# A change to a kernel

A Trainium2 kernel in raw Bass. Each change is traced through the code before it is run; then its result is given, and at the end why.

## The inputs

The reference program's inputs, by name, type and shape:

~~~text
r_bottom_output: float32 [512, 128]
ids: int32 [512, 26]
tbl_0: float32 [1250, 128]
tbl_1: float32 [12500, 128]
tbl_2: float32 [1000, 128]
tbl_3: float32 [1250, 128]
tbl_4: float32 [1000, 128]
tbl_5: float32 [1250, 128]
tbl_6: float32 [1000, 128]
tbl_7: float32 [125000, 128]
tbl_8: float32 [1000, 128]
tbl_9: float32 [1000, 128]
tbl_10: float32 [1250, 128]
tbl_11: float32 [12500, 128]
tbl_12: float32 [12500, 128]
tbl_13: float32 [1000, 128]
tbl_14: float32 [1250, 128]
tbl_15: float32 [12500, 128]
tbl_16: float32 [1250, 128]
tbl_17: float32 [1000, 128]
tbl_18: float32 [12500, 128]
tbl_19: float32 [1000, 128]
tbl_20: float32 [12500, 128]
tbl_21: float32 [12500, 128]
tbl_22: float32 [1000, 128]
tbl_23: float32 [12500, 128]
tbl_24: float32 [1000, 128]
tbl_25: float32 [1000, 128]
W_top1: float32 [479, 512]
b_top1: float32 [512]
W_top2: float32 [512, 256]
b_top2: float32 [256]
W_top3: float32 [256, 1]
~~~

## The kernel

This version passes the check below.

~~~python
from contextlib import ExitStack
import concourse.bass as bass
from concourse import mybir
ALU = mybir.AluOpType
ACT = mybir.ActivationFunctionType
F32 = mybir.dt.float32
I32 = mybir.dt.int32
P = 128
Q = 32
TABLES = 26
F = TABLES + 1
HALF = F // 2
PAIRS = HALF * F
CH = 3
KP = PAIRS // CH
BLK = P // Q
GRP = 4
BANK = 512
def pair_order():
    rows = []
    for step in range(1, HALF + 1):
        for f in range(F):
            lo, hi = sorted((f, (f + step) % F))
            rows.append(lo * F - lo * (lo + 1) // 2 + hi - lo - 1)
    return rows
def dlrm(nc, bottom, ids, tables, w_pairs, w_bottom, b1, w2, b2, w3, out):
    B, D = bottom.shape
    N1 = w_pairs.shape[1]
    N2 = w2.shape[1]
    T = B // P
    K2 = N1 // P
    GROUPS = [range(f, min(f + GRP, F)) for f in range(0, F, GRP)]
    NG = len(GROUPS)
    QB = Q // 2
    with ExitStack() as ctx:
        def sb(name, shape, dt=F32):
            return ctx.enter_context(nc.sbuf_tensor(name, shape, dt))
        def ps(name, shape):
            return ctx.enter_context(nc.psum_tensor(name, shape, F32))
        def sem(name):
            return ctx.enter_context(nc.semaphore(name))
        idx = sb("idx", [P, T, TABLES], I32)
        rows = sb("rows", [P, T, F, D])
        ident = sb("ident", [P, P])
        emb = sb("emb", [P, T, P * F + 8])
        gram = sb("gram", [P, 2, F + HALF, Q])
        pairs = sb("pairs", [P, 2, PAIRS])
        zt = sb("zt", [P, 2, CH, P])
        h1 = sb("h1", [P, 2, N1])
        h1t = sb("h1t", [P, 2, K2, P])
        h2 = sb("h2", [P, 2, N2])
        prod = sb("prod", [P, 2, N2])
        y = sb("y", [P, T])
        w1s = sb("w1s", [P, CH + 1, N1])
        w2s = sb("w2s", [P, K2, N2])
        w3s = sb("w3s", [P, N2])
        b2s = sb("b2s", [1, N2])
        ones = sb("ones", [1, P])
        psT = [ps(f"psT{i}", [P, BANK]) for i in range(2)]
        psG = ps("psG", [P, 2, BANK])
        psA = ps("psA", [P, BANK])
        psB = ps("psB", [P, BANK])
        ids_in = sem("ids_in")
        bottom_in = sem("bottom_in")
        w1_in = sem("w1_in")
        w2_in = sem("w2_in")
        w3_in = sem("w3_in")
        rows_in = [[sem(f"rows_in_{t}_{g}") for g in range(NG)] for t in range(T)]
        ident_zero = sem("ident_zero")
        ident_ok = sem("ident_ok")
        pads_ok = sem("pads_ok")
        turned = sem("turned")
        emb_ok = sem("emb_ok")
        gram_ok = sem("gram_ok")
        gram_out = sem("gram_out")
        wrap_ok = sem("wrap_ok")
        pairs_ok = sem("pairs_ok")
        zt_ps = sem("zt_ps")
        zt_ok = sem("zt_ok")
        h1_ps = sem("h1_ps")
        h1_ok = sem("h1_ok")
        h1t_ps = sem("h1t_ps")
        h1t_ok = sem("h1t_ok")
        h2_ps = sem("h2_ps")
        h2_ok = sem("h2_ok")
        y_ok = sem("y_ok")
        y_out = sem("y_out")
        block = ctx.enter_context(nc.Block())
        @block.sync
        def _(sp):
            sp.dma_start(idx[:], ids.rearrange("(t p) f -> p t f", p=P)).then_inc(ids_in, 16)
            sp.dma_start(rows[:, :, 0, :], bottom.rearrange("(t p) d -> p t d", p=P)).then_inc(bottom_in, 16)
            sp.dma_start(w1s[0:KP, 0:CH, :], w_pairs.rearrange("(c k) n -> k c n", k=KP)).then_inc(w1_in, 16)
            sp.dma_start(w1s[:, CH, :], w_bottom).then_inc(w1_in, 16)
            sp.dma_start(w1s[KP:KP + 1, 0, :], b1.rearrange("(a n) -> a n", a=1)).then_inc(w1_in, 16)
            sp.dma_start(w2s[:], w2.rearrange("(c k) n -> k c n", k=P)).then_inc(w2_in, 16)
            sp.dma_start(b2s[:], b2.rearrange("(a n) -> a n", a=1)).then_inc(w2_in, 16)
            sp.dma_start(w3s[:], w3.rearrange("n a -> a n").to_broadcast((P, N2))).then_inc(w3_in, 16)
            for t in range(T):
                sp.wait_ge(y_ok, t + 1)
                sp.dma_start(out[t * P:(t + 1) * P, :], y[:, t:t + 1]).then_inc(y_out, 16)
            sp.wait_ge(y_out, 16 * T)
        @block.gpsimd
        def _(pool):
            nc.gpsimd.memset(ident[:], 0.0).then_inc(ident_zero, 1)
            pool.wait_ge(ident_zero, 1)
            nc.gpsimd.affine_select(out=ident[:], in_=ident[:], compare_op=ALU.not_equal, fill=1.0, base=0,
                                    pattern=[[-1, P]], channel_multiplier=1).then_inc(ident_ok, 1)
            pool.wait_ge(ids_in, 16)
            for t in range(T):
                for g, group in enumerate(GROUPS):
                    for f in group:
                        if f:
                            nc.gpsimd.indirect_dma_start(
                                rows[:, t, f, :], None, tables[f - 1],
                                bass.IndirectOffsetOnAxis(idx[:, t, f - 1:f], 0)).then_inc(rows_in[t][g], 16)
        @block.tensor
        def _(pe):
            def turn(t, g):
                n = t * NG + g
                if g == 0:
                    pe.wait_ge(bottom_in, 16)
                pe.wait_ge(rows_in[t][g], 16 * len([f for f in GROUPS[g] if f]))
                if n >= 2:
                    pe.wait_ge(emb_ok, n - 1)
                for i, f in enumerate(GROUPS[g]):
                    last = nc.tensor.transpose(psT[n % 2][:, i * P:(i + 1) * P], rows[:, t, f, :], ident[:])
                last.then_inc(turned, 1)
            def products(t):
                pe.wait_ge(emb_ok, NG * (t + 1))
                if t == 0:
                    pe.wait_ge(pads_ok, 1)
                else:
                    pe.wait_ge(gram_out, t)
                for q in range(Q):
                    for j in range(BLK):
                        at = (Q * j + q) * F
                        last = nc.tensor.matmul(
                            psG[Q * j:Q * j + Q, q // QB, (q % QB) * F:(q % QB + 1) * F],
                            emb[:, t, at:at + Q], emb[:, t, at:at + F], start=True, stop=True)
                last.then_inc(gram_ok, 1)
            def turn_pairs(t):
                pe.wait_ge(pairs_ok, t + 1)
                if t >= 1:
                    pe.wait_ge(h1t_ok, t)
                for m in range(CH):
                    last = nc.tensor.transpose(psA[0:KP, m * P:(m + 1) * P],
                                               pairs[:, t % 2, m * KP:(m + 1) * KP], ident[:])
                last.then_inc(zt_ps, 1)
            def layer1(t):
                pe.wait_ge(zt_ok, t + 1)
                if t == 0:
                    pe.wait_ge(w1_in, 48)
                else:
                    pe.wait_ge(h2_ok, t)
                bot = emb[:, t, 0:P * F].rearrange("p (b f) -> p f b", f=F)[:, 0, :]
                nc.tensor.matmul(psB[:], bot, w1s[:, CH, :], start=True, stop=False)
                for m in range(CH):
                    k = KP + (m == 0)
                    last = nc.tensor.matmul(psB[:], zt[0:k, t % 2, m, :], w1s[0:k, m, :],
                                            start=False, stop=(m == CH - 1))
                last.then_inc(h1_ps, 1)
            def turn_h1(t):
                pe.wait_ge(h1_ok, t + 1)
                for c in range(K2):
                    last = nc.tensor.transpose(psA[:, c * P:(c + 1) * P], h1[:, t % 2, c * P:(c + 1) * P], ident[:])
                last.then_inc(h1t_ps, 1)
            def layer2(t):
                pe.wait_ge(h1t_ok, t + 1)
                if t == 0:
                    pe.wait_ge(w2_in, 32)
                for c in range(K2):
                    nc.tensor.matmul(psB[:, 0:N2], h1t[:, t % 2, c, :], w2s[:, c, :], start=(c == 0), stop=False)
                nc.tensor.matmul(psB[:, 0:N2], ones[:], b2s[:], start=False, stop=True).then_inc(h2_ps, 1)
            pe.wait_ge(ident_ok, 1)
            for g in range(NG):
                turn(0, g)
            for t in range(T):
                products(t)
                stages = [turn_pairs, layer1, turn_h1, layer2]
                if t + 1 < T:
                    for g in range(NG):
                        turn(t + 1, g)
                        if g < len(stages):
                            stages[g](t)
                else:
                    for stage in stages:
                        stage(t)
        @block.scalar
        def _(act):
            def copy_emb(t, g):
                n = t * NG + g
                act.wait_ge(turned, n + 1)
                group = GROUPS[g]
                dst = emb[:, t, 0:P * F].rearrange("p (b f) -> p f b", f=F)[:, group[0]:group[-1] + 1, :]
                src = psT[n % 2][:, 0:len(group) * P].rearrange("p (f b) -> p f b", b=P)
                nc.scalar.activation(dst, src, ACT.Copy).then_inc(emb_ok, 1)
            def relu1(t):
                act.wait_ge(h1_ps, t + 1)
                if t >= 2:
                    act.wait_ge(h1t_ps, t - 1)
                nc.scalar.activation(h1[:, t % 2, :], psB[:], ACT.Relu).then_inc(h1_ok, 1)
            def relu2(t):
                act.wait_ge(h2_ps, t + 1)
                if t >= 2:
                    act.wait_ge(y_ok, t - 1)
                nc.scalar.activation(h2[:, t % 2, :], psB[:, 0:N2], ACT.Relu).then_inc(h2_ok, 1)
            for g in range(NG):
                copy_emb(0, g)
            for t in range(T):
                after = {1: relu1, 3: relu2}
                for g in range(NG):
                    if t + 1 < T:
                        copy_emb(t + 1, g)
                    if g in after:
                        after[g](t)
        @block.vector
        def _(dve):
            nc.vector.memset(ones[:], 1.0)
            nc.vector.memset(zt[:], 1.0)
            nc.vector.memset(emb[:, :, P * F:P * F + 8], 0.0).then_inc(pads_ok, 1)
            dve.wait_ge(pads_ok, 1)
            for t in range(T):
                dve.wait_ge(gram_ok, t + 1)
                if t >= 2:
                    dve.wait_ge(zt_ps, t - 1)
                src = psG[:, :, 0:QB * F].rearrange("p c (q f) -> p f c q", f=F)
                nc.vector.transpose(gram[:, t % 2, 0:F, :], src).then_inc(gram_out, 1)
                dve.wait_ge(gram_out, t + 1)
                nc.vector.tensor_copy(gram[:, t % 2, F:F + HALF, HALF + 1:F],
                                      gram[:, t % 2, 0:HALF, HALF + 1:F]).then_inc(wrap_ok, 1)
                dve.wait_ge(wrap_ok, t + 1)
                g = gram[:, t % 2]
                cyclic = bass.AP(g.tensor, g.offset + Q, [list(g.ap[0]), [Q, HALF], [Q + 1, F]])
                nc.vector.tensor_copy(pairs[:, t % 2].rearrange("p (s f) -> p s f", f=F),
                                      cyclic).then_inc(pairs_ok, 1)
                dve.wait_ge(zt_ps, t + 1)
                if t >= 2:
                    dve.wait_ge(h1_ps, t - 1)
                nc.vector.tensor_copy(zt[0:KP, t % 2].rearrange("p c b -> p (c b)"),
                                      psA[0:KP, 0:CH * P]).then_inc(zt_ok, 1)
                dve.wait_ge(h1t_ps, t + 1)
                if t >= 2:
                    dve.wait_ge(h2_ps, t - 1)
                nc.vector.tensor_copy(h1t[:, t % 2].rearrange("p c b -> p (c b)"), psA[:]).then_inc(h1t_ok, 1)
                dve.wait_ge(h2_ok, t + 1)
                if t == 0:
                    dve.wait_ge(w3_in, 16)
                nc.vector.tensor_tensor_reduce(prod[:, t % 2, :], h2[:, t % 2, :], w3s[:], 1.0, 0.0,
                                               ALU.mult, ALU.add, y[:, t:t + 1]).then_inc(y_ok, 1)
def kernel(**inputs):
    import numpy as np
    import concourse.bacc as bacc
    from concourse.bass_utils import run_bass_kernel_spmd
    nc = bacc.Bacc("TRN2", target_bir_lowering=False, num_devices=1)
    arrays = {}
    def dram(name, array):
        arrays[name] = np.ascontiguousarray(array)
        return nc.dram_tensor(name, arrays[name].shape, mybir.dt.from_np(arrays[name].dtype),
                              kind="ExternalInput").ap()
    w1 = np.asarray(inputs["W_top1"])
    pairs = pair_order()
    args = [
        dram("bottom", inputs["r_bottom_output"]),
        dram("ids", inputs["ids"]),
        [dram(f"tbl_{i}", inputs[f"tbl_{i}"]) for i in range(TABLES)],
        dram("w_pairs", w1[pairs]),
        dram("w_bottom", w1[len(pairs):]),
        dram("b_top1", inputs["b_top1"]),
        dram("w_top2", inputs["W_top2"]),
        dram("b_top2", inputs["b_top2"]),
        dram("w_top3", inputs["W_top3"]),
    ]
    batch = inputs["ids"].shape[0]
    out = nc.dram_tensor("scores", (batch, 1), F32, kind="ExternalOutput").ap()
    dlrm(nc, *args, out)
    r = run_bass_kernel_spmd(nc, [arrays], core_ids=[0])
    return r.results[0]["scores"]
~~~

## The check

Each version is built for the chip and then run in the instruction-level simulator with its race detector on. The run must end, and the outputs must be finite and agree with the reference within bounds. A version can fail by a data race, a semaphore race, a deadlock, NaN or inf, wrong values, a read of memory that it has not written, or a refusal by the build. The simulator fills memory that was never written with NaN and refuses most reads of bytes that still belong to an earlier tile.

## Change 1, to the kernel above

~~~diff
--- before.py
+++ after.py
@@ -4,34 +4,87 @@
 ALU = mybir.AluOpType
 ACT = mybir.ActivationFunctionType
 F32 = mybir.dt.float32
+F32R = mybir.dt.float32r
 I32 = mybir.dt.int32
 P = 128
 Q = 32
+BLK = P // Q
+BANK = 512
 TABLES = 26
 F = TABLES + 1
 HALF = F // 2
 PAIRS = HALF * F
 CH = 3
 KP = PAIRS // CH
-BLK = P // Q
 GRP = 4
-BANK = 512
-def pair_order():
+HOT_ROWS = 1000
+HOT_TABLES = 9
+SUB = 8
+ACT_SUB = 2
+RAW = 2
+IDS = 3
+FILL = 4
+TILE_OF = [1, 0, 2, 3]
+SLOT_OF = [1, 0, 1, 2]
+def features(heights):
+    hot = [i for i, h in enumerate(heights) if h == HOT_ROWS][:HOT_TABLES]
+    cold = [i for i in range(TABLES) if i not in hot]
+    return [0] + [i + 1 for i in cold] + [i + 1 for i in hot], 1 + len(cold)
+def pair_order(order):
     rows = []
     for step in range(1, HALF + 1):
         for f in range(F):
-            lo, hi = sorted((f, (f + step) % F))
+            lo, hi = sorted((order[f], order[(f + step) % F]))
             rows.append(lo * F - lo * (lo + 1) // 2 + hi - lo - 1)
     return rows
-def dlrm(nc, bottom, ids, tables, w_pairs, w_bottom, b1, w2, b2, w3, out):
+def work_order(hot, groups):
+    first = [("turn", 0, g) for g in range(groups)] + [("turn", 1, g) for g in range(2)]
+    order = []
+    for u in range(hot):
+        order.append(("hot", u))
+        while first and len(order) - u - 1 < (u + 1) * (groups + 2) // hot:
+            order.append(first.pop(0))
+    order += first
+    stages = [(name, 0) for name in ("products", "pairs", "layer1", "hidden", "layer2")]
+    stages += [("turn", 1, g) for g in range(2, groups)]
+    later = [(name, 1) for name in ("products", "pairs", "layer1", "hidden", "layer2")]
+    turns = [("turn", 2, g) for g in range(groups)]
+    fill = [("hot", hot + u) for u in range(hot)]
+    main = stages + later
+    for i, step in enumerate(main):
+        order.append(step)
+        while fill and (hot - len(fill)) * len(main) < (i + 1) * hot:
+            order.append(fill.pop(0))
+        if i >= len(stages) and turns:
+            order.append(turns.pop(0))
+    order += fill + turns
+    turns = [("turn", 3, g) for g in range(groups)]
+    for name in ("products", "pairs", "layer1", "hidden", "layer2"):
+        order.append((name, 2))
+        if turns:
+            order.append(turns.pop(0))
+    order += turns
+    order += [(name, 3) for name in ("products", "pairs", "layer1", "hidden", "layer2")]
+    return order
+def dlrm(nc, bottom, ids, ids_hot, tables, w_pairs, w_bottom, b1, w2, b2, w3, out):
     B, D = bottom.shape
     N1 = w_pairs.shape[1]
     N2 = w2.shape[1]
     T = B // P
+    HB = B // 2
     K2 = N1 // P
-    GROUPS = [range(f, min(f + GRP, F)) for f in range(0, F, GRP)]
+    FEATS, COLD = features([t.shape[0] for t in tables])
+    HOT = F - COLD
+    UNITS = 2 * HOT
+    GROUPS = [range(f, min(f + GRP, COLD)) for f in range(0, COLD, GRP)]
     NG = len(GROUPS)
     QB = Q // 2
+    FULL = (SUB - 1) * P
+    REST = HOT_ROWS - FULL
+    SPAN = P * F + 8
+    ORDER = work_order(HOT, NG)
+    fills = [step for step in ORDER if step[0] in ("hot", "turn")]
+    NTH = {step: n for n, step in enumerate(fills)}
     with ExitStack() as ctx:
         def sb(name, shape, dt=F32):
             return ctx.enter_context(nc.sbuf_tensor(name, shape, dt))
@@ -40,47 +93,78 @@
         def sem(name):
             return ctx.enter_context(nc.semaphore(name))
         idx = sb("idx", [P, T, TABLES], I32)
-        rows = sb("rows", [P, T, F, D])
+        bot = sb("bot", [P, T, D])
+        rows = sb("rows", [P, 2, COLD - 1, D])
         ident = sb("ident", [P, P])
-        emb = sb("emb", [P, T, P * F + 8])
-        gram = sb("gram", [P, 2, F + HALF, Q])
-        pairs = sb("pairs", [P, 2, PAIRS])
-        zt = sb("zt", [P, 2, CH, P])
-        h1 = sb("h1", [P, 2, N1])
-        h1t = sb("h1t", [P, 2, K2, P])
-        h2 = sb("h2", [P, 2, N2])
-        prod = sb("prod", [P, 2, N2])
+        emb = sb("emb", [P, 3, SPAN])
+        raw = sb("raw", [P, RAW, SUB, D])
+        hot_hi = sb("hot_hi", [P, HOT, SUB, D], F32R)
+        hot_lo = sb("hot_lo", [P, HOT, SUB, D], F32R)
+        spread = sb("spread", [P, IDS, HB], I32)
+        row_id = sb("row_id", [P, SUB])
+        row_neg = sb("row_neg", [P, SUB])
+        apart = sb("apart", [P, ACT_SUB, HB])
+        onehot = sb("onehot", [P, 2, SUB, HB], F32R)
+        gram = sb("gram", [P, F + HALF, Q])
+        pairs = sb("pairs", [P, PAIRS])
+        z_hi = sb("z_hi", [P, CH, P], F32R)
+        z_lo = sb("z_lo", [P, CH, P], F32R)
+        h1 = sb("h1", [P, N1])
+        h1_hi = sb("h1_hi", [P, K2, P], F32R)
+        h1_lo = sb("h1_lo", [P, K2, P], F32R)
+        h2 = sb("h2", [P, N2])
+        prod = sb("prod", [P, N2])
         y = sb("y", [P, T])
-        w1s = sb("w1s", [P, CH + 1, N1])
-        w2s = sb("w2s", [P, K2, N2])
+        wb = sb("wb", [P, N1])
+        w1_hi = sb("w1_hi", [P, CH, N1], F32R)
+        w1_lo = sb("w1_lo", [P, CH, N1], F32R)
+        w2_hi = sb("w2_hi", [P, K2, N2], F32R)
+        w2_lo = sb("w2_lo", [P, K2, N2], F32R)
         w3s = sb("w3s", [P, N2])
         b2s = sb("b2s", [1, N2])
         ones = sb("ones", [1, P])
-        psT = [ps(f"psT{i}", [P, BANK]) for i in range(2)]
+        w1_raw = raw[:].rearrange("p r k d -> p (r k d)")[:, 0:CH * N1]
+        w2_raw = raw[:].rearrange("p r k d -> p (r k d)")[:, 0:K2 * N2]
+        psF = [ps(f"psF{i}", [P, BANK]) for i in range(FILL)]
         psG = ps("psG", [P, 2, BANK])
         psA = ps("psA", [P, BANK])
         psB = ps("psB", [P, BANK])
         ids_in = sem("ids_in")
         bottom_in = sem("bottom_in")
+        raw_in = [sem(f"raw_in_{k}") for k in range(HOT)]
+        spread_in = [sem(f"spread_in_{i}") for i in range(IDS)]
         w1_in = sem("w1_in")
         w2_in = sem("w2_in")
+        wb_in = sem("wb_in")
         w3_in = sem("w3_in")
-        rows_in = [[sem(f"rows_in_{t}_{g}") for g in range(NG)] for t in range(T)]
+        rows_in = [[sem(f"rows_in_{s}_{g}") for g in range(NG)] for s in range(T)]
         ident_zero = sem("ident_zero")
         ident_ok = sem("ident_ok")
-        pads_ok = sem("pads_ok")
-        turned = sem("turned")
-        emb_ok = sem("emb_ok")
+        ids_ok = sem("ids_ok")
+        neg_ok = sem("neg_ok")
+        set_ok = sem("set_ok")
+        hi_ok = sem("hi_ok")
+        lo_ok = sem("lo_ok")
+        w_hi_ok = sem("w_hi_ok")
+        w_lo_ok = sem("w_lo_ok")
+        apart_ok = sem("apart_ok")
+        act_cols = sem("act_cols")
+        dve_cols = sem("dve_cols")
+        cols_used = sem("cols_used")
+        filled = sem("filled")
+        emptied = sem("emptied")
         gram_ok = sem("gram_ok")
         gram_out = sem("gram_out")
         wrap_ok = sem("wrap_ok")
         pairs_ok = sem("pairs_ok")
-        zt_ps = sem("zt_ps")
-        zt_ok = sem("zt_ok")
+        z_ps = sem("z_ps")
+        z_hi_ok = sem("z_hi_ok")
+        z_lo_ok = sem("z_lo_ok")
         h1_ps = sem("h1_ps")
         h1_ok = sem("h1_ok")
         h1t_ps = sem("h1t_ps")
-        h1t_ok = sem("h1t_ok")
+        h1_hi_ok = sem("h1_hi_ok")
+        h1_lo_ok = sem("h1_lo_ok")
         h2_ps = sem("h2_ps")
         h2_ok = sem("h2_ok")
         y_ok = sem("y_ok")
@@ -88,166 +172,321 @@
         block = ctx.enter_context(nc.Block())
         @block.sync
         def _(sp):
+            def load_table(k):
+                if k >= RAW:
+                    sp.wait_ge(lo_ok, k - RAW + 1)
+                table = tables[FEATS[COLD + k] - 1]
+                sp.dma_start(raw[:, k % RAW, 0:SUB - 1, :],
+                             table[0:FULL, :].rearrange("(p k) d -> p k d", k=SUB - 1)).then_inc(raw_in[k], 16)
+                sp.dma_start(raw[0:REST, k % RAW, SUB - 1, :], table[FULL:HOT_ROWS, :]).then_inc(raw_in[k], 16)
+            def load_ids(u):
+                if u >= IDS:
+                    sp.wait_ge(act_cols, u - IDS + 1)
+                    sp.wait_ge(dve_cols, u - IDS + 1)
+                h, k = divmod(u, HOT)
+                sp.dma_start(spread[:, u % IDS, :],
+                             ids_hot[k:k + 1, h * HB:(h + 1) * HB].to_broadcast((P, HB))).then_inc(spread_in[u % IDS], 16)
             sp.dma_start(idx[:], ids.rearrange("(t p) f -> p t f", p=P)).then_inc(ids_in, 16)
-            sp.dma_start(rows[:, :, 0, :], bottom.rearrange("(t p) d -> p t d", p=P)).then_inc(bottom_in, 16)
-            sp.dma_start(w1s[0:KP, 0:CH, :], w_pairs.rearrange("(c k) n -> k c n", k=KP)).then_inc(w1_in, 16)
-            sp.dma_start(w1s[:, CH, :], w_bottom).then_inc(w1_in, 16)
-            sp.dma_start(w1s[KP:KP + 1, 0, :], b1.rearrange("(a n) -> a n", a=1)).then_inc(w1_in, 16)
-            sp.dma_start(w2s[:], w2.rearrange("(c k) n -> k c n", k=P)).then_inc(w2_in, 16)
-            sp.dma_start(b2s[:], b2.rearrange("(a n) -> a n", a=1)).then_inc(w2_in, 16)
+            load_ids(0)
+            load_table(0)
+            load_ids(1)
+            load_table(1)
+            load_ids(2)
+            sp.dma_start(bot[:], bottom.rearrange("(t p) d -> p t d", p=P)).then_inc(bottom_in, 16)
+            for k in range(2, HOT):
+                load_table(k)
+                load_ids(k + 1)
+            sp.wait_ge(lo_ok, HOT)
+            sp.dma_start(w1_raw[0:KP, :].rearrange("p (c n) -> p c n", n=N1),
+                         w_pairs.rearrange("(c k) n -> k c n", k=KP)).then_inc(w1_in, 16)
+            sp.dma_start(w1_raw[KP:KP + 1, 0:N1], b1.rearrange("(a n) -> a n", a=1)).then_inc(w1_in, 16)
+            sp.dma_start(wb[:], w_bottom).then_inc(wb_in, 16)
+            sp.dma_start(b2s[:], b2.rearrange("(a n) -> a n", a=1)).then_inc(wb_in, 16)
             sp.dma_start(w3s[:], w3.rearrange("n a -> a n").to_broadcast((P, N2))).then_inc(w3_in, 16)
-            for t in range(T):
-                sp.wait_ge(y_ok, t + 1)
+            load_ids(HOT + 1)
+            sp.wait_ge(w_lo_ok, 1)
+            sp.dma_start(w2_raw.rearrange("p (c n) -> p c n", n=N2),
+                         w2.rearrange("(c k) n -> k c n", k=P)).then_inc(w2_in, 16)
+            for u in range(HOT + 2, UNITS):
+                load_ids(u)
+            for s in range(T):
+                t = TILE_OF[s]
+                sp.wait_ge(y_ok, s + 1)
                 sp.dma_start(out[t * P:(t + 1) * P, :], y[:, t:t + 1]).then_inc(y_out, 16)
             sp.wait_ge(y_out, 16 * T)
         @block.gpsimd
         def _(pool):
+            nc.gpsimd.iota(row_id[:, 0:SUB - 1], [[1, SUB - 1]], base=0, channel_multiplier=SUB - 1,
+                           allow_small_or_imprecise_dtypes=True).then_inc(ids_ok, 1)
+            nc.gpsimd.iota(row_id[:, SUB - 1:SUB], [[1, 1]], base=FULL, channel_multiplier=1,
+                           allow_small_or_imprecise_dtypes=True).then_inc(ids_ok, 1)
             nc.gpsimd.memset(ident[:], 0.0).then_inc(ident_zero, 1)
             pool.wait_ge(ident_zero, 1)
             nc.gpsimd.affine_select(out=ident[:], in_=ident[:], compare_op=ALU.not_equal, fill=1.0, base=0,
                                     pattern=[[-1, P]], channel_multiplier=1).then_inc(ident_ok, 1)
             pool.wait_ge(ids_in, 16)
-            for t in range(T):
+            for s in range(T):
                 for g, group in enumerate(GROUPS):
+                    if s >= 2:
+                        pool.wait_ge(filled, NTH["turn", s - 2, g] + 1)
                     for f in group:
                         if f:
+                            table = FEATS[f] - 1
                             nc.gpsimd.indirect_dma_start(
-                                rows[:, t, f, :], None, tables[f - 1],
-                                bass.IndirectOffsetOnAxis(idx[:, t, f - 1:f], 0)).then_inc(rows_in[t][g], 16)
+                                rows[:, s % 2, f - 1, :], None, tables[table],
+                                bass.IndirectOffsetOnAxis(idx[:, TILE_OF[s], table:table + 1], 0)
+                            ).then_inc(rows_in[s][g], 16)
         @block.tensor
         def _(pe):
-            def turn(t, g):
-                n = t * NG + g
-                if g == 0:
-                    pe.wait_ge(bottom_in, 16)
-                pe.wait_ge(rows_in[t][g], 16 * len([f for f in GROUPS[g] if f]))
-                if n >= 2:
-                    pe.wait_ge(emb_ok, n - 1)
-                for i, f in enumerate(GROUPS[g]):
-                    last = nc.tensor.transpose(psT[n % 2][:, i * P:(i + 1) * P], rows[:, t, f, :], ident[:])
-                last.then_inc(turned, 1)
-            def products(t):
-                pe.wait_ge(emb_ok, NG * (t + 1))
-                if t == 0:
-                    pe.wait_ge(pads_ok, 1)
-                else:
-                    pe.wait_ge(gram_out, t)
-                for q in range(Q):
-                    for j in range(BLK):
-                        at = (Q * j + q) * F
-                        last = nc.tensor.matmul(
-                            psG[Q * j:Q * j + Q, q // QB, (q % QB) * F:(q % QB + 1) * F],
-                            emb[:, t, at:at + Q], emb[:, t, at:at + F], start=True, stop=True)
-                last.then_inc(gram_ok, 1)
-            def turn_pairs(t):
-                pe.wait_ge(pairs_ok, t + 1)
-                if t >= 1:
-                    pe.wait_ge(h1t_ok, t)
-                for m in range(CH):
-                    last = nc.tensor.transpose(psA[0:KP, m * P:(m + 1) * P],
-                                               pairs[:, t % 2, m * KP:(m + 1) * KP], ident[:])
-                last.then_inc(zt_ps, 1)
-            def layer1(t):
-                pe.wait_ge(zt_ok, t + 1)
-                if t == 0:
-                    pe.wait_ge(w1_in, 48)
-                else:
-                    pe.wait_ge(h2_ok, t)
-                bot = emb[:, t, 0:P * F].rearrange("p (b f) -> p f b", f=F)[:, 0, :]
-                nc.tensor.matmul(psB[:], bot, w1s[:, CH, :], start=True, stop=False)
-                for m in range(CH):
-                    k = KP + (m == 0)
-                    last = nc.tensor.matmul(psB[:], zt[0:k, t % 2, m, :], w1s[0:k, m, :],
-                                            start=False, stop=(m == CH - 1))
-                last.then_inc(h1_ps, 1)
-            def turn_h1(t):
-                pe.wait_ge(h1_ok, t + 1)
-                for c in range(K2):
-                    last = nc.tensor.transpose(psA[:, c * P:(c + 1) * P], h1[:, t % 2, c * P:(c + 1) * P], ident[:])
-                last.then_inc(h1t_ps, 1)
-            def layer2(t):
-                pe.wait_ge(h1t_ok, t + 1)
-                if t == 0:
-                    pe.wait_ge(w2_in, 32)
-                for c in range(K2):
-                    nc.tensor.matmul(psB[:, 0:N2], h1t[:, t % 2, c, :], w2s[:, c, :], start=(c == 0), stop=False)
-                nc.tensor.matmul(psB[:, 0:N2], ones[:], b2s[:], start=False, stop=True).then_inc(h2_ps, 1)
+            def split_product(dst, parts, start, stop):
+                (a_hi, a_lo), (b_hi, b_lo) = parts
+                nc.tensor.matmul(dst, a_hi, b_hi, start=start, stop=False)
+                nc.tensor.matmul(dst, a_hi, b_lo, start=False, stop=False)
+                return nc.tensor.matmul(dst, a_lo, b_hi, start=False, stop=stop)
             pe.wait_ge(ident_ok, 1)
-            for g in range(NG):
-                turn(0, g)
-            for t in range(T):
-                products(t)
-                stages = [turn_pairs, layer1, turn_h1, layer2]
-                if t + 1 < T:
-                    for g in range(NG):
-                        turn(t + 1, g)
-                        if g < len(stages):
-                            stages[g](t)
-                else:
-                    for stage in stages:
-                        stage(t)
+            for step in ORDER:
+                name, s = step[0], step[1]
+                if name in ("hot", "turn"):
+                    n = NTH[step]
+                    if n >= FILL:
+                        pe.wait_ge(emptied, n - FILL + 1)
+                if name == "hot":
+                    u = s
+                    h, k = divmod(u, HOT)
+                    if h == 0:
+                        pe.wait_ge(hi_ok, k + 1)
+                        pe.wait_ge(lo_ok, k + 1)
+                    pe.wait_ge(act_cols, u + 1)
+                    pe.wait_ge(dve_cols, u + 1)
+                    for b in range(SUB):
+                        kr = P if b < SUB - 1 else REST
+                        for part in (hot_hi, hot_lo):
+                            last = nc.tensor.matmul(psF[n % FILL][:, 0:HB], part[0:kr, k, b, :],
+                                                    onehot[0:kr, u % 2, b, :],
+                                                    start=(b == 0 and part is hot_hi),
+                                                    stop=(b == SUB - 1 and part is hot_lo))
+                    last.then_inc(filled, 1)
+                elif name == "turn":
+                    g = step[2]
+                    if g == 0:
+                        pe.wait_ge(bottom_in, 16)
+                    pe.wait_ge(rows_in[s][g], 16 * len([f for f in GROUPS[g] if f]))
+                    for i, f in enumerate(GROUPS[g]):
+                        src = rows[:, s % 2, f - 1, :] if f else bot[:, TILE_OF[s], :]
+                        last = nc.tensor.transpose(psF[n % FILL][:, i * P:(i + 1) * P], src, ident[:])
+                    last.then_inc(filled, 1)
+                elif name == "products":
+                    pe.wait_ge(emptied, max(NTH["turn", s, NG - 1], NTH["hot", HOT * (1 + s // 2) - 1]) + 1)
+                    pe.wait_ge(set_ok, 1)
+                    if s >= 1:
+                        pe.wait_ge(gram_out, s)
+                    slot = SLOT_OF[s]
+                    for q in range(Q):
+                        for j in range(BLK):
+                            at = (Q * j + q) * F
+                            last = nc.tensor.matmul(
+                                psG[Q * j:Q * j + Q, q // QB, (q % QB) * F:(q % QB + 1) * F],
+                                emb[:, slot, at:at + Q], emb[:, slot, at:at + F], start=True, stop=True)
+                    last.then_inc(gram_ok, 1)
+                elif name == "pairs":
+                    pe.wait_ge(pairs_ok, s + 1)
+                    if s >= 1:
+                        pe.wait_ge(h1_lo_ok, s)
+                    for m in range(CH):
+                        last = nc.tensor.transpose(psA[0:KP, m * P:(m + 1) * P],
+                                                   pairs[:, m * KP:(m + 1) * KP], ident[:])
+                    last.then_inc(z_ps, 1)
+                elif name == "layer1":
+                    pe.wait_ge(z_hi_ok, s + 1)
+                    pe.wait_ge(z_lo_ok, s + 1)
+                    if s == 0:
+                        pe.wait_ge(w_hi_ok, 1)
+                        pe.wait_ge(w_lo_ok, 1)
+                        pe.wait_ge(wb_in, 32)
+                    else:
+                        pe.wait_ge(h2_ok, s)
+                    x = emb[:, SLOT_OF[s], 0:P * F].rearrange("p (b f) -> p f b", f=F)[:, 0, :]
+                    nc.tensor.matmul(psB[:], x, wb[:], start=True, stop=False)
+                    for m in range(CH):
+                        kr = KP + (m == 0)
+                        last = split_product(psB[:], ((z_hi[0:kr, m, :], z_lo[0:kr, m, :]),
+                                                      (w1_hi[0:kr, m, :], w1_lo[0:kr, m, :])),
+                                             False, m == CH - 1)
+                    last.then_inc(h1_ps, 1)
+                elif name == "hidden":
+                    pe.wait_ge(h1_ok, s + 1)
+                    for c in range(K2):
+                        last = nc.tensor.transpose(psA[:, c * P:(c + 1) * P], h1[:, c * P:(c + 1) * P], ident[:])
+                    last.then_inc(h1t_ps, 1)
+                elif name == "layer2":
+                    if s == 0:
+                        pe.wait_ge(w_hi_ok, 2)
+                        pe.wait_ge(w_lo_ok, 2)
+                    nc.tensor.matmul(psB[:, 0:N2], ones[:], b2s[:], start=True, stop=False)
+                    pe.wait_ge(h1_hi_ok, s + 1)
+                    pe.wait_ge(h1_lo_ok, s + 1)
+                    for c in range(K2):
+                        last = split_product(psB[:, 0:N2], ((h1_hi[:, c, :], h1_lo[:, c, :]),
+                                                            (w2_hi[:, c, :], w2_lo[:, c, :])),
+                                             False, c == K2 - 1)
+                    last.then_inc(h2_ps, 1)
         @block.scalar
         def _(act):
-            def copy_emb(t, g):
-                n = t * NG + g
-                act.wait_ge(turned, n + 1)
-                group = GROUPS[g]
-                dst = emb[:, t, 0:P * F].rearrange("p (b f) -> p f b", f=F)[:, group[0]:group[-1] + 1, :]
-                src = psT[n % 2][:, 0:len(group) * P].rearrange("p (f b) -> p f b", b=P)
-                nc.scalar.activation(dst, src, ACT.Copy).then_inc(emb_ok, 1)
-            def relu1(t):
-                act.wait_ge(h1_ps, t + 1)
-                if t >= 2:
-                    act.wait_ge(h1t_ps, t - 1)
-                nc.scalar.activation(h1[:, t % 2, :], psB[:], ACT.Relu).then_inc(h1_ok, 1)
-            def relu2(t):
-                act.wait_ge(h2_ps, t + 1)
-                if t >= 2:
-                    act.wait_ge(y_ok, t - 1)
-                nc.scalar.activation(h2[:, t % 2, :], psB[:, 0:N2], ACT.Relu).then_inc(h2_ok, 1)
-            for g in range(NG):
-                copy_emb(0, g)
-            for t in range(T):
-                after = {1: relu1, 3: relu2}
-                for g in range(NG):
-                    if t + 1 < T:
-                        copy_emb(t + 1, g)
-                    if g in after:
-                        after[g](t)
+            def table_hi(k):
+                act.wait_ge(raw_in[k], 32)
+                nc.scalar.activation(hot_hi[:, k, 0:SUB - 1, :], raw[:, k % RAW, 0:SUB - 1, :], ACT.Copy)
+                nc.scalar.activation(hot_hi[0:REST, k, SUB - 1, :], raw[0:REST, k % RAW, SUB - 1, :],
+                                     ACT.Copy).then_inc(hi_ok, 1)
+            def columns(u):
+                act.wait_ge(spread_in[u % IDS], 16 * (u // IDS + 1))
+                if u >= 1:
+                    act.wait_ge(act_cols, u)
+                for b in range(ACT_SUB):
+                    last = nc.scalar.activation(apart[:, b, :], spread[:, u % IDS, :], ACT.Abs,
+                                                bias=row_neg[:, b:b + 1])
+                last.then_inc(apart_ok, 1)
+                act.wait_ge(apart_ok, u + 1)
+                if u >= 2:
+                    act.wait_ge(cols_used, u - 1)
+                nc.scalar.activation(onehot[:, u % 2, 0:ACT_SUB, :], apart[:], ACT.Relu,
+                                     bias=1.0, scale=-1.0).then_inc(act_cols, 1)
+            act.wait_ge(neg_ok, 1)
+            columns(0)
+            table_hi(0)
+            for step in ORDER:
+                name, s = step[0], step[1]
+                if name in ("hot", "turn"):
+                    if name == "hot" and s + 1 < UNITS:
+                        if s + 1 < HOT:
+                            table_hi(s + 1)
+                        columns(s + 1)
+                    n = NTH[step]
+                    act.wait_ge(filled, n + 1)
+                if name == "hot":
+                    h, k = divmod(s, HOT)
+                    if h == 1:
+                        act.wait_ge(gram_ok, 1)
+                    dst = emb[:, h:h + 2, 0:P * F].rearrange("p t (b f) -> p f t b", f=F)[:, COLD + k]
+                    src = psF[n % FILL][:, 0:HB].rearrange("p (t b) -> p t b", b=P)
+                    nc.scalar.activation(dst, src, ACT.Copy).then_inc(emptied, 1)
+                elif name == "turn":
+                    group = GROUPS[step[2]]
+                    if s == 2:
+                        act.wait_ge(gram_ok, 1)
+                    dst = emb[:, SLOT_OF[s], 0:P * F].rearrange("p (b f) -> p f b", f=F)
+                    src = psF[n % FILL][:, 0:len(group) * P].rearrange("p (f b) -> p f b", b=P)
+                    nc.scalar.activation(dst[:, group[0]:group[-1] + 1, :], src, ACT.Copy).then_inc(emptied, 1)
+                elif name == "products" and s == 0:
+                    act.wait_ge(set_ok, 1)
+                    act.wait_ge(w1_in, 32)
+                    nc.scalar.activation(w1_hi[0:KP + 1, 0, :], w1_raw[0:KP + 1, 0:N1], ACT.Copy)
+                    nc.scalar.activation(w1_hi[0:KP, 1:CH, :].rearrange("p c n -> p (c n)"),
+                                         w1_raw[0:KP, N1:CH * N1], ACT.Copy).then_inc(w_hi_ok, 1)
+                elif name == "pairs":
+                    act.wait_ge(z_ps, s + 1)
+                    if s >= 1:
+                        act.wait_ge(h1_ps, s)
+                    nc.scalar.activation(z_hi[0:KP].rearrange("p c b -> p (c b)"), psA[0:KP, 0:CH * P],
+                                         ACT.Copy).then_inc(z_hi_ok, 1)
+                    if s == 0:
+                        act.wait_ge(w2_in, 16)
+                        nc.scalar.activation(w2_hi[:].rearrange("p c n -> p (c n)"), w2_raw,
+                                             ACT.Copy).then_inc(w_hi_ok, 1)
+                elif name == "layer1":
+                    act.wait_ge(h1_ps, s + 1)
+                    if s >= 1:
+                        act.wait_ge(h1t_ps, s)
+                    nc.scalar.activation(h1[:], psB[:], ACT.Relu).then_inc(h1_ok, 1)
+                elif name == "hidden":
+                    act.wait_ge(h1t_ps, s + 1)
+                    if s >= 1:
+                        act.wait_ge(h2_ps, s)
+                    nc.scalar.activation(h1_hi[:].rearrange("p c b -> p (c b)"), psA[:], ACT.Copy).then_inc(h1_hi_ok, 1)
+                elif name == "layer2":
+                    act.wait_ge(h2_ps, s + 1)
+                    if s >= 1:
+                        act.wait_ge(y_ok, s)
+                    nc.scalar.activation(h2[:], psB[:, 0:N2], ACT.Relu).then_inc(h2_ok, 1)
         @block.vector
         def _(dve):
+            def table_lo(k):
+                dve.wait_ge(hi_ok, k + 1)
+                nc.vector.tensor_tensor(hot_lo[:, k, 0:SUB - 1, :], raw[:, k % RAW, 0:SUB - 1, :],
+                                        hot_hi[:, k, 0:SUB - 1, :].bitcast(F32), ALU.subtract)
+                nc.vector.tensor_tensor(hot_lo[0:REST, k, SUB - 1, :], raw[0:REST, k % RAW, SUB - 1, :],
+                                        hot_hi[0:REST, k, SUB - 1, :].bitcast(F32), ALU.subtract).then_inc(lo_ok, 1)
+            def columns(u):
+                dve.wait_ge(spread_in[u % IDS], 16 * (u // IDS + 1))
+                if u >= 2:
+                    dve.wait_ge(cols_used, u - 1)
+                own = SUB - ACT_SUB
+                src = spread[:, u % IDS, :]
+                row = row_id[:, ACT_SUB:SUB]
+                nc.vector.tensor_tensor(onehot[:, u % 2, ACT_SUB:SUB, :],
+                                        bass.AP(src.tensor, src.offset, [list(src.ap[0]), [0, own], [1, HB]]),
+                                        bass.AP(row.tensor, row.offset, [list(row.ap[0]), [1, own], [0, HB]]),
+                                        ALU.is_equal).then_inc(dve_cols, 1)
+            dve.wait_ge(ids_ok, 2)
+            nc.vector.tensor_scalar(row_neg[:], row_id[:], -1.0, None, ALU.mult).then_inc(neg_ok, 1)
+            columns(0)
             nc.vector.memset(ones[:], 1.0)
-            nc.vector.memset(zt[:], 1.0)
-            nc.vector.memset(emb[:, :, P * F:P * F + 8], 0.0).then_inc(pads_ok, 1)
-            dve.wait_ge(pads_ok, 1)
-            for t in range(T):
-                dve.wait_ge(gram_ok, t + 1)
-                if t >= 2:
-                    dve.wait_ge(zt_ps, t - 1)
-                src = psG[:, :, 0:QB * F].rearrange("p c (q f) -> p f c q", f=F)
-                nc.vector.transpose(gram[:, t % 2, 0:F, :], src).then_inc(gram_out, 1)
-                dve.wait_ge(gram_out, t + 1)
-                nc.vector.tensor_copy(gram[:, t % 2, F:F + HALF, HALF + 1:F],
-                                      gram[:, t % 2, 0:HALF, HALF + 1:F]).then_inc(wrap_ok, 1)
-                dve.wait_ge(wrap_ok, t + 1)
-                g = gram[:, t % 2]
-                cyclic = bass.AP(g.tensor, g.offset + Q, [list(g.ap[0]), [Q, HALF], [Q + 1, F]])
-                nc.vector.tensor_copy(pairs[:, t % 2].rearrange("p (s f) -> p s f", f=F),
-                                      cyclic).then_inc(pairs_ok, 1)
-                dve.wait_ge(zt_ps, t + 1)
-                if t >= 2:
-                    dve.wait_ge(h1_ps, t - 1)
-                nc.vector.tensor_copy(zt[0:KP, t % 2].rearrange("p c b -> p (c b)"),
-                                      psA[0:KP, 0:CH * P]).then_inc(zt_ok, 1)
-                dve.wait_ge(h1t_ps, t + 1)
-                if t >= 2:
-                    dve.wait_ge(h2_ps, t - 1)
-                nc.vector.tensor_copy(h1t[:, t % 2].rearrange("p c b -> p (c b)"), psA[:]).then_inc(h1t_ok, 1)
-                dve.wait_ge(h2_ok, t + 1)
-                if t == 0:
-                    dve.wait_ge(w3_in, 16)
-                nc.vector.tensor_tensor_reduce(prod[:, t % 2, :], h2[:, t % 2, :], w3s[:], 1.0, 0.0,
-                                               ALU.mult, ALU.add, y[:, t:t + 1]).then_inc(y_ok, 1)
+            nc.vector.memset(z_hi[:].bitcast(F32), 1.0)
+            nc.vector.memset(z_lo[:].bitcast(F32), 0.0)
+            nc.vector.memset(emb[:, :, P * F:SPAN], 0.0).then_inc(set_ok, 1)
+            table_lo(0)
+            for step in ORDER:
+                name, s = step[0], step[1]
+                if name == "hot" and s + 1 < UNITS:
+                    columns(s + 1)
+                    if s + 1 < HOT:
+                        table_lo(s + 1)
+                elif name == "products":
+                    if s == 0:
+                        dve.wait_ge(w_hi_ok, 1)
+                        nc.vector.tensor_tensor(w1_lo[0:KP + 1, 0, :], w1_raw[0:KP + 1, 0:N1],
+                                                w1_hi[0:KP + 1, 0, :].bitcast(F32), ALU.subtract)
+                        nc.vector.tensor_tensor(w1_lo[0:KP, 1:CH, :].rearrange("p c n -> p (c n)"),
+                                                w1_raw[0:KP, N1:CH * N1],
+                                                w1_hi[0:KP, 1:CH, :].rearrange("p c n -> p (c n)").bitcast(F32),
+                                                ALU.subtract).then_inc(w_lo_ok, 1)
+                    dve.wait_ge(gram_ok, s + 1)
+                    src = psG[:, :, 0:QB * F].rearrange("p c (q f) -> p f c q", f=F)
+                    nc.vector.transpose(gram[:, 0:F, :], src).then_inc(gram_out, 1)
+                    dve.wait_ge(gram_out, s + 1)
+                    nc.vector.tensor_copy(gram[:, F:F + HALF, HALF + 1:F],
+                                          gram[:, 0:HALF, HALF + 1:F]).then_inc(wrap_ok, 1)
+                    dve.wait_ge(wrap_ok, s + 1)
+                    if s >= 1:
+                        dve.wait_ge(z_ps, s)
+                    g = gram[:]
+                    cyclic = bass.AP(g.tensor, g.offset + Q, [list(g.ap[0]), [Q, HALF], [Q + 1, F]])
+                    nc.vector.tensor_copy(pairs[:].rearrange("p (s f) -> p s f", f=F), cyclic).then_inc(pairs_ok, 1)
+                elif name == "pairs":
+                    dve.wait_ge(z_hi_ok, s + 1)
+                    if s >= 1:
+                        dve.wait_ge(h1_ps, s)
+                    nc.vector.tensor_tensor(z_lo[0:KP].rearrange("p c b -> p (c b)"), psA[0:KP, 0:CH * P],
+                                            z_hi[0:KP].rearrange("p c b -> p (c b)").bitcast(F32),
+                                            ALU.subtract).then_inc(z_lo_ok, 1)
+                    if s == 0:
+                        dve.wait_ge(w_hi_ok, 2)
+                        nc.vector.tensor_tensor(w2_lo[:].rearrange("p c n -> p (c n)"), w2_raw,
+                                                w2_hi[:].rearrange("p c n -> p (c n)").bitcast(F32),
+                                                ALU.subtract).then_inc(w_lo_ok, 1)
+                elif name == "hidden":
+                    dve.wait_ge(h1_hi_ok, s + 1)
+                    if s >= 1:
+                        dve.wait_ge(h2_ps, s)
+                    nc.vector.tensor_tensor(h1_lo[:].rearrange("p c b -> p (c b)"), psA[:],
+                                            h1_hi[:].rearrange("p c b -> p (c b)").bitcast(F32),
+                                            ALU.subtract).then_inc(h1_lo_ok, 1)
+                elif name == "layer2":
+                    dve.wait_ge(h2_ok, s + 1)
+                    if s == 0:
+                        dve.wait_ge(w3_in, 16)
+                    t = TILE_OF[s]
+                    nc.vector.tensor_tensor_reduce(prod[:], h2[:], w3s[:], 1.0, 0.0,
+                                                   ALU.mult, ALU.add, y[:, t:t + 1]).then_inc(y_ok, 1)
 def kernel(**inputs):
     import numpy as np
     import concourse.bacc as bacc
@@ -258,21 +497,22 @@
         arrays[name] = np.ascontiguousarray(array)
         return nc.dram_tensor(name, arrays[name].shape, mybir.dt.from_np(arrays[name].dtype),
                               kind="ExternalInput").ap()
+    order, cold = features([inputs[f"tbl_{i}"].shape[0] for i in range(TABLES)])
     w1 = np.asarray(inputs["W_top1"])
-    pairs = pair_order()
+    ids = np.asarray(inputs["ids"])
     args = [
         dram("bottom", inputs["r_bottom_output"]),
-        dram("ids", inputs["ids"]),
+        dram("ids", ids),
+        dram("ids_hot", ids[:, [f - 1 for f in order[cold:]]].T),
         [dram(f"tbl_{i}", inputs[f"tbl_{i}"]) for i in range(TABLES)],
-        dram("w_pairs", w1[pairs]),
-        dram("w_bottom", w1[len(pairs):]),
+        dram("w_pairs", w1[pair_order(order)]),
+        dram("w_bottom", w1[PAIRS:]),
         dram("b_top1", inputs["b_top1"]),
         dram("w_top2", inputs["W_top2"]),
         dram("b_top2", inputs["b_top2"]),
         dram("w_top3", inputs["W_top3"]),
     ]
-    batch = inputs["ids"].shape[0]
-    out = nc.dram_tensor("scores", (batch, 1), F32, kind="ExternalOutput").ap()
+    out = nc.dram_tensor("scores", (ids.shape[0], 1), F32, kind="ExternalOutput").ap()
     dlrm(nc, *args, out)
     r = run_bass_kernel_spmd(nc, [arrays], core_ids=[0])
     return r.results[0]["scores"]
~~~

### Trace

1. The diff, hunk by hunk.
 - Constants: `HOT_ROWS`, `SUB=8`, `ACT_SUB=2`, `RAW=2`, `IDS=3`, `FILL=4`, `TILE_OF`, `SLOT_OF`, plus `features`, `pair_order(order)` and `work_order`.
 - Buffers: `emb` goes to 3 slots; `rows` to 2 slots of cold features; new `raw`, `hot_hi`, `hot_lo`, `spread`, `row_id`, `row_neg`, `apart`, `onehot` and hi/lo weights and activations; `psF` has 4 banks.
 - Semaphores: new ones include `act_cols`, `dve_cols`, `cols_used`, `filled`, `emptied`, `set_ok`, `hi_ok`, `lo_ok`.
 - Sync: `load_table`, `load_ids`, staged weights through `raw`.
 - Pool: two `iota`, gathers guarded by `filled`.
 - Tensor: one loop over `ORDER`; one-hot matmuls replace the gathers of hot tables.
 - Scalar and vector: `table_hi`, `table_lo`, `columns`, evacuations and hi/lo splits over the same `ORDER`.
 - Host: `ids_hot` and permuted weights.

2. Space. Nine hot tables give `COLD`=18, `HOT`=9, `UNITS`=18, `NG`=5. The code fixes N1=512 (`psB[:]`), D=128 and T=4 (`TILE_OF`); N2 is taken as 256. Bytes per partition: idx 416, bot 2048, rows 17408, ident 512, emb 41568, raw 8192, hot_hi and hot_lo 73728, spread 3072, row_id and row_neg 64, apart 2048, onehot 16384, gram 5120, pairs 1404, z 3072, the three h1 buffers 6144, h2 and prod 2048, y 16, wb 2048, w1 parts 12288, w2 parts 8192, w3s, b2s and ones 2560. The sum is 208332. The Trainium skill's page on SBUF gives about 208 KiB usable. It fits by about 4,500 bytes under that N2. PSUM is 4 + 2 + 1 + 1 = 8 banks, exactly all of them.

3. Do row numbers agree with the table layout? `FULL`=896, `REST`=104. The table loads as `"(p k) d -> p k d"` with k=7, so row 7p+k; `iota` with step 1 and channel multiplier 7 gives 7p+k. Column 7 gets 896+p, matching `table[FULL:HOT_ROWS, :]`. The last sub-block uses `kr = REST`, so the unwritten rows 104..127 of `hot_hi[:, k, 7]` are not read. Closed.

4. Work order by hand. u=0 gives hot 0 with no turn, since 1*7//9=0. u=1 gives hot 1 then turn (0,0). By u=8 all seven first turns are placed. Then come products 0, hot 9, pairs 0, hot 10, layer1 0, hot 11, and so on. In-order pairing of `filled` and `emptied` holds because all engines use the same `ORDER`.

5. Start of the vector stream. `dve.wait_ge(ids_ok, 2)` is met by the two iotas, then `row_neg` increments `neg_ok`. `columns(0)` waits `spread_in[0]` at 16, takes no other wait, and increments `dve_cols` to 1. After the memsets, `table_lo(0)` waits `hi_ok` 1. In the loop hot 0 brings `columns(1)`: again no `cols_used` wait, since `if u >= 2` is false. `dve_cols` becomes 2. Then `table_lo(1)` waits `hi_ok` 2.

6. Start of the scalar stream. `neg_ok` 1, then `columns(0)`: `apart` written, `apart_ok` 1, `act_cols` 1. `table_hi(0)` waits `raw_in[0]` 32, which two DMAs supply, and `hi_ok` becomes 1. Step hot 0: `table_hi(1)` and `columns(1)`, `act_cols` 2, then a wait for `filled` 1.

7. Tensor at hot 0: `ident_ok`, `hi_ok` 1, `lo_ok` 1, `act_cols` 1, `dve_cols` 1 are all reachable. Sixteen matmuls go to `psF[0]`, then `last.then_inc(filled, 1)`. Scalar evacuates into `emb[:, 0:2]` and increments `emptied`.

8. Step hot 1. Tensor needs `hi_ok` 2, `lo_ok` 2, `act_cols` 2, `dve_cols` 2, and can run, raising `filled` to 2. Scalar first runs `table_hi(2)`: `load_table(2)` waits `lo_ok` 1, which is met. Then comes `columns(2)`, with `spread_in[2]` at 16 from the third id load. It writes `apart`, then reaches `if u >= 2: act.wait_ge(cols_used, u - 1)`, which is `cols_used >= 1`.

9. Who increments `cols_used`? The natural place is the tensor engine after reading `onehot[:, u % 2]`. The hot branch ends with `last.then_inc(filled, 1)` and nothing else. The turn branch also increments only `filled`. The other tensor increments are `gram_ok`, `z_ps`, `h1_ps`, `h1t_ps` and `h2_ps`. Scalar increments `hi_ok`, `apart_ok`, `act_cols`, `emptied`, `w_hi_ok`, `z_hi_ok`, `h1_ok`, `h1_hi_ok`, `h2_ok`. Vector increments `neg_ok`, `dve_cols`, `set_ok`, `lo_ok`, `w_lo_ok`, `gram_out`, `wrap_ok`, `pairs_ok`, `z_lo_ok`, `h1_lo_ok`, `y_ok`. Pool and sync raise only their own. The name `cols_used` stands in its `sem(...)` line and in two waits, and nowhere as an increment. The diff is whole at these places, so no line is hidden.

10. Consequence. Vector in its hot 1 step calls `columns(2)` and halts at `dve.wait_ge(cols_used, 1)`; scalar halts at the same value. Tensor completes hot 1, does turn (0,0) once its gathers land (n=2 < 4, no `emptied` wait), then at hot 2 waits for `act_cols` 3, which stays at 2. Sync stops at a later `act_cols`/`lo_ok` wait. No engine can move, on every schedule.

11. Can an earlier fault be met? Up to unit 1, `onehot` uses slots 0 and 1 once each, so there is no overwrite. `apart` is guarded by `act_cols` and `apart_ok`. `raw` slot 0 is reloaded only after `lo_ok` 1, which follows `hi_ok` 1. Indirect gathers wait `ids_in`. No race appears there. For the build, the fp32r operands come from instructions that write F32R tiles; the memsets of `z_hi` and `z_lo` go through `bitcast(F32)` with 1.0 and 0.0. The Trainium skill does not say whether a builder check objects, so a refusal stays a small possibility.

12. Remaining places, briefly. Hot units 9..17 write slots 1 and 2 after `gram_ok` 1; layer1 of s=0 reads only feature 0 of slot 1, and turn (2,0), which rewrites it, follows layer1 in tensor order, with `filled` raised by a later tensor instruction. `products` waits for the later of its last turn and last hot unit. These look sound but are never reached.

13. Weighing. The missing increment of `cols_used` is certain and stops both column builders at unit 2, long before any output is written. A build refusal over fp32r is the only fault that could come earlier, and no line shows it. The forecast is a hang.

Verdict before the run: it deadlocks (chance of passing: 2 in 100).

### Result

The version deadlocked.

~~~text
DeadlockException: Deadlock detected!
simulate(): machine quiescent with 13 timeline(s) still parked — deadlock:
  Core 0: ACT is stuck at I-1552 (Activation, kernel.py:351): cols_used (Sem150) is 0 and must be >= 1. Nothing found on this core adds to it.
  Core 0: DVE is stuck at I-1834 (TensorTensor, kernel.py:425): cols_used (Sem150) is 0 and must be >= 1. Nothing found on this core adds to it.
  Core 0: PE is stuck at I-420 (EventSemaphore, just before kernel.py:264): lo_ok (Sem144) is 2 and must be >= 3. DVE I-1837 (TensorTensor, kernel.py:416) would add 1, but comes 2 instructions after I-1834, where DVE is stuck; 6 more instructions would add to it.
  Core 0: SP is stuck at I-74 (DMACopy, kernel.py:179
~~~

## Trying a fix

Step 9 found this fault: ACT at I-1552 and DVE at I-1834 both need `cols_used` at 1, and it is 0. PE is parked earlier than step 10 says, on `lo_ok`, 2 of 3. `filled` already counts each hot unit's last read of `onehot`, so both waits can use it.

~~~diff
--- before.py
+++ after.py
@@ -151,5 +151,4 @@
         act_cols = sem("act_cols")
         dve_cols = sem("dve_cols")
-        cols_used = sem("cols_used")
         filled = sem("filled")
         emptied = sem("emptied")
@@ -348,5 +347,5 @@
                 act.wait_ge(apart_ok, u + 1)
                 if u >= 2:
-                    act.wait_ge(cols_used, u - 1)
+                    act.wait_ge(filled, NTH["hot", u - 2] + 1)
                 nc.scalar.activation(onehot[:, u % 2, 0:ACT_SUB, :], apart[:], ACT.Relu,
                                      bias=1.0, scale=-1.0).then_inc(act_cols, 1)
@@ -419,5 +418,5 @@
                 dve.wait_ge(spread_in[u % IDS], 16 * (u // IDS + 1))
                 if u >= 2:
-                    dve.wait_ge(cols_used, u - 1)
+                    dve.wait_ge(filled, NTH["hot", u - 2] + 1)
                 own = SUB - ACT_SUB
                 src = spread[:, u % IDS, :]
~~~

Slot `u % 2` was last read by hot unit u-2, whose last matmul raises `filled` to `NTH["hot", u - 2] + 1`. PE alone adds to it, in `ORDER`, and that unit needs no columns of unit u, so no cycle arises. The count includes turns, which `NTH` covers. No buffer or semaphore is added. The remaining risk is a second fault in the later stages, which the hang kept from running, or the error of the split products. Chance of passing: 85 in 100.

The patched version passed the check.

The pass confirms that the two waits on `cols_used`, which nothing raised, were the fault and that the later stages, reached now, end with values within bounds; the patched version was not run on a chip. It cures the fault and gives up nothing. Of its waits only DVE's adds order: ACT calls `columns(u)` in step hot u-1, after its own `act.wait_ge(filled, n + 1)` for hot u-2. Neither was tested alone.

## Why change 1 failed

The rule comes from the code: a wait that guards a slot's reuse needs an increment that follows the reads it guards. Before the change each such wait had one: `dve.wait_ge(h1_ps, t - 1)` guarded `zt`, and `layer1`, which read it, raised `h1_ps`. The Trainium skill's hang page lists unsatisfiable semaphore waits as a cause of hangs, so a chip would hang too (not run).

The trace in hindsight. Step 9 decided it: the search of every increment found none for `cols_used`, and step 8 fixed the first blocked unit at 2.

Step 10 is false on the tensor engine: "at hot 2 waits for `act_cols` 3". With h = 0 the code waits `hi_ok` 3, then `lo_ok` 3, before `act_cols`, and vector runs `columns(2)` before `table_lo(2)`, so `lo_ok` stays at 2.

Step 2's sum of 208332 bytes recounts correctly, but rests on an assumed N2 of 256 and nine hot tables.

Step 11's doubt about the fp32r memsets is settled: the failing version built and ran to a deadlock, and the patched version passed with those lines unchanged. Step 12's overwrite guards stand unchanged in the patched version, whose run reached them and passed.

To carry over. When a rewrite adds semaphores for slot reuse, match every waited name with an increment, and every read of the slot with a waited increment that is ordered after it. It may stand on another engine than a reader's: `lo_ok` on vector also covers scalar's reads of `raw`, since vector waits for `hi_ok` first. Start at the first trip where a guard such as `u >= 2` makes the wait live.
